# Reordering the residual addition on GPSIMD and the second layer norm's statistics on VectorE inside the attention pipeline

A Trainium2 kernel in raw Bass, reviewed for correctness before it was run.

## The reference

~~~python
import numpy as np
import jax
import jax.numpy as jnp
def _softmax(x, axis=-1):
    return jax.nn.softmax(x, axis=axis)
def _gelu(x):
    return jax.nn.gelu(x, approximate=True)
def _silu(x):
    return jax.nn.silu(x)
def _sigmoid(x):
    return jax.nn.sigmoid(x)
def _layernorm(x, axis=-1, eps=1e-05):
    m = jnp.mean(x, axis=axis, keepdims=True)
    v = jnp.var(x, axis=axis, keepdims=True)
    return (x - m) / jnp.sqrt(v + eps)
def _scatter_add(tgt, idx, src, axis=0):
    return tgt.at[idx].add(src)
def _segment_sum(src, seg, n):
    return jax.ops.segment_sum(src, seg, n)
kernel_name = 'mk_cond_seq_d2_seqx_r8_97dd11'
def setup_inputs(seed: int=0):
    np.random.seed(seed)
    _w = jnp.asarray
    def _rec_inputs():
        import jax
        import jax.numpy as jnp
        _rk = jax.random.key(seed)
        x = 1.648e-05 + 1 * jax.random.normal(jax.random.fold_in(_rk, 1), (16, 128, 144), jnp.float32)
        _lenS = 128 - jax.random.randint(jax.random.fold_in(_rk, 7), (16,), 0, max(1, 128 // 4) + 1, jnp.int32)
        _lenS2 = 128 - jax.random.randint(jax.random.fold_in(_rk, 8), (16,), 0, max(1, 128 // 4) + 1, jnp.int32)
        cond_1152 = 0.00914911 + 1.00357 * jax.random.normal(jax.random.fold_in(_rk, 11), (16, 144), jnp.float32)
        return (x, cond_1152)
    x, cond_1152 = _rec_inputs()
    def _L0_cond_setup():
        import jax, jax.numpy as jnp
        import numpy as np
        B, L, C = (8, 128, 144)
        H = 16
        D = C // H
        FF = int(C * 4.0)
        EPS = 1e-06
        def _layernorm(x):
            mu = jnp.mean(x, axis=-1, keepdims=True)
            var = jnp.mean(jnp.square(x - mu), axis=-1, keepdims=True)
            return (x - mu) * jax.lax.rsqrt(var + EPS)
        def _modulate(x, shift, scale):
            return x * (1.0 + scale) + shift
        def _attention(h, W_qkv, b_qkv, W_proj, b_proj):
            b, l, c = h.shape
            qkv = h @ W_qkv + b_qkv
            qkv = qkv.reshape(b, l, 3, H, D)
            q, k, v = (qkv[:, :, 0], qkv[:, :, 1], qkv[:, :, 2])
            scale = D ** (-0.5)
            scores = jnp.einsum('blhd,bmhd->bhlm', q * scale, k)
            attn = jax.nn.softmax(scores, axis=-1)
            o = jnp.einsum('bhlm,bmhd->blhd', attn, v).reshape(b, l, c)
            return o @ W_proj + b_proj
        key = jax.random.key(seed)
        ks = jax.random.split(key, 12)
        s = 0.02
        return {'x': jax.random.normal(ks[0], (B, L, C), jnp.float32), 'c': jax.random.normal(ks[1], (B, 1, C), jnp.float32), 'W_qkv': jax.random.normal(ks[2], (C, 3 * C), jnp.float32) * s, 'b_qkv': jnp.zeros((3 * C,), jnp.float32), 'W_proj': jax.random.normal(ks[3], (C, C), jnp.float32) * s, 'b_proj': jnp.zeros((C,), jnp.float32), 'W_fc1': jax.random.normal(ks[4], (C, FF), jnp.float32) * s, 'b_fc1': jnp.zeros((FF,), jnp.float32), 'W_fc2': jax.random.normal(ks[5], (FF, C), jnp.float32) * s, 'b_fc2': jnp.zeros((C,), jnp.float32), 'W_ada': jax.random.normal(ks[6], (C, 6 * C), jnp.float32) * s, 'b_ada': jnp.zeros((6 * C,), jnp.float32)}
    _L0_cond_all = _L0_cond_setup()
    _L0_cond_in = {k: v for k, v in _L0_cond_all.items() if k in ('W_qkv', 'b_qkv', 'W_proj', 'b_proj', 'W_fc1', 'b_fc1', 'W_fc2', 'b_fc2', 'W_ada', 'b_ada')}
    del _L0_cond_all
    def _L1_cond_setup():
        import jax, jax.numpy as jnp
        import numpy as np
        from jax.scipy.linalg import expm
        N, D, COND_DIM = (144, 64, 144)
        B, T = (16, 128)
        def _rotation(cond, W, b):
            v = jax.nn.silu(cond) @ W.T + b
            iu, ju = jnp.triu_indices(D, k=1)
            A = jnp.zeros((cond.shape[0], D, D), dtype=v.dtype)
            A = A.at[:, iu, ju].set(v).at[:, ju, iu].set(-v)
            return expm(A)
        key = jax.random.key(seed)
        k1, k2, k3, k4, k5 = jax.random.split(key, 5)
        x = jax.random.normal(k1, (B, T, N), dtype=jnp.float32)
        cond = jax.random.normal(k2, (B, COND_DIM), dtype=jnp.float32)
        P = jax.random.normal(k3, (N, D), dtype=jnp.float32)
        n_skew = D * (D - 1) // 2
        bound = 1.0 / np.sqrt(COND_DIM)
        W = jax.random.uniform(k4, (n_skew, COND_DIM), minval=-bound, maxval=bound, dtype=jnp.float32)
        b = jax.random.uniform(k5, (n_skew,), minval=-bound, maxval=bound, dtype=jnp.float32)
        return {'x': x, 'cond': cond, 'P': P, 'W': W, 'b': b}
    _L1_cond_all = _L1_cond_setup()
    _L1_cond_in = {k: v for k, v in _L1_cond_all.items() if k in ('P', 'W', 'b')}
    del _L1_cond_all
    return {'x': x, 'cond_1152': cond_1152, 'L0_cond_W_qkv': _L0_cond_in['W_qkv'], 'L0_cond_b_qkv': _L0_cond_in['b_qkv'], 'L0_cond_W_proj': _L0_cond_in['W_proj'], 'L0_cond_b_proj': _L0_cond_in['b_proj'], 'L0_cond_W_fc1': _L0_cond_in['W_fc1'], 'L0_cond_b_fc1': _L0_cond_in['b_fc1'], 'L0_cond_W_fc2': _L0_cond_in['W_fc2'], 'L0_cond_b_fc2': _L0_cond_in['b_fc2'], 'L0_cond_W_ada': _L0_cond_in['W_ada'], 'L0_cond_b_ada': _L0_cond_in['b_ada'], 'L1_cond_P': _L1_cond_in['P'], 'L1_cond_W': _L1_cond_in['W'], 'L1_cond_b': _L1_cond_in['b']}
def reference(x, cond_1152, L0_cond_W_qkv, L0_cond_b_qkv, L0_cond_W_proj, L0_cond_b_proj, L0_cond_W_fc1, L0_cond_b_fc1, L0_cond_W_fc2, L0_cond_b_fc2, L0_cond_W_ada, L0_cond_b_ada, L1_cond_P, L1_cond_W, L1_cond_b):
    import jax
    import jax.numpy as jnp
    def _L0_cond_ref(x, c, W_qkv, b_qkv, W_proj, b_proj, W_fc1, b_fc1, W_fc2, b_fc2, W_ada, b_ada):
        import jax, jax.numpy as jnp
        import numpy as np
        B, L, C = (8, 128, 144)
        H = 16
        D = C // H
        FF = int(C * 4.0)
        EPS = 1e-06
        def _layernorm(x):
            mu = jnp.mean(x, axis=-1, keepdims=True)
            var = jnp.mean(jnp.square(x - mu), axis=-1, keepdims=True)
            return (x - mu) * jax.lax.rsqrt(var + EPS)
        def _modulate(x, shift, scale):
            return x * (1.0 + scale) + shift
        def _attention(h, W_qkv, b_qkv, W_proj, b_proj):
            b, l, c = h.shape
            qkv = h @ W_qkv + b_qkv
            qkv = qkv.reshape(b, l, 3, H, D)
            q, k, v = (qkv[:, :, 0], qkv[:, :, 1], qkv[:, :, 2])
            scale = D ** (-0.5)
            scores = jnp.einsum('blhd,bmhd->bhlm', q * scale, k)
            attn = jax.nn.softmax(scores, axis=-1)
            o = jnp.einsum('bhlm,bmhd->blhd', attn, v).reshape(b, l, c)
            return o @ W_proj + b_proj
        ada = jax.nn.silu(c) @ W_ada + b_ada
        shift_msa, scale_msa, gate_msa, shift_mlp, scale_mlp, gate_mlp = jnp.split(ada, 6, axis=-1)
        h = _modulate(_layernorm(x), shift_msa, scale_msa)
        x = x + gate_msa * _attention(h, W_qkv, b_qkv, W_proj, b_proj)
        h = _modulate(_layernorm(x), shift_mlp, scale_mlp)
        mlp = jax.nn.gelu(h @ W_fc1 + b_fc1, approximate=True) @ W_fc2 + b_fc2
        x = x + gate_mlp * mlp
        return x
    def _L1_cond_ref(x, cond, P, W, b):
        import jax, jax.numpy as jnp
        import numpy as np
        from jax.scipy.linalg import expm
        N, D, COND_DIM = (144, 64, 144)
        B, T = (16, 128)
        def _rotation(cond, W, b):
            v = jax.nn.silu(cond) @ W.T + b
            iu, ju = jnp.triu_indices(D, k=1)
            A = jnp.zeros((cond.shape[0], D, D), dtype=v.dtype)
            A = A.at[:, iu, ju].set(v).at[:, ju, iu].set(-v)
            return expm(A)
        U, _ = jnp.linalg.qr(P)
        R = _rotation(cond, W, b)
        z = jnp.einsum('btn,nd->btd', x, U)
        z_rot = jnp.einsum('btd,bde->bte', z, R)
        x_rot = x + jnp.einsum('btd,nd->btn', z_rot - z, U)
        return x_rot
    x = _L0_cond_ref(x, cond_1152[:, None, :], L0_cond_W_qkv, L0_cond_b_qkv, L0_cond_W_proj, L0_cond_b_proj, L0_cond_W_fc1, L0_cond_b_fc1, L0_cond_W_fc2, L0_cond_b_fc2, L0_cond_W_ada, L0_cond_b_ada)
    x = _L1_cond_ref(x, cond_1152, L1_cond_P, L1_cond_W, L1_cond_b)
    return x
_drawn_inputs = setup_inputs
def setup_inputs(seed=0):
    import zlib
    import numpy as np
    out = dict(_drawn_inputs(seed))
    spreads = {'L0_cond_b_qkv': (0.0, 0.8),
     'L0_cond_b_proj': (0.0, 0.482),
     'L0_cond_b_fc1': (0.0, 0.8),
     'L0_cond_b_fc2': (0.0, 0.479),
     'L0_cond_b_ada': (0.0, 0.502)}
    factors = {'L0_cond_W_qkv': 8.0,
     'L0_cond_W_proj': 8.0,
     'L0_cond_W_fc1': 5.383,
     'L0_cond_W_fc2': 5.013}
    for name, (base, spread) in spreads.items():
        noise = np.random.default_rng([zlib.crc32(name.encode()), seed]).standard_normal(out[name].shape)
        drawn = base * np.exp(spread * noise) if base else spread * noise
        out[name] = jnp.asarray(drawn.astype(out[name].dtype))
    for name, factor in factors.items():
        out[name] = (out[name] * factor).astype(out[name].dtype)
    return out
~~~

## The kernel before

This version passed the check below.

Parts that the change does not touch are left out, as marked.

~~~python
from contextlib import ExitStack
from math import factorial
import concourse.bass as bass
from concourse import mybir
ALU = mybir.AluOpType
ACT = mybir.ActivationFunctionType
AX = mybir.AxisListType
F32 = mybir.dt.float32
BF16 = mybir.dt.bfloat16
I32 = mybir.dt.int32
class Links:
    def __init__(self, eng, sem, apart=None):
        self.eng, self.sem, self.base, self.n, self.apart = eng, sem, 0, 0, apart
    def link(self, ins):
        self.n += 1
        ins.then_inc(self.sem, 1)
        wait(self.eng, self.sem, self.base + self.n, self.apart)
    def mark(self, ins):
        self.n += 1
        ins.then_inc(self.sem, 1)
        return self.n
    def need(self, mark):
# ... lines 23 to 44 left out
def adaln_block_then_rotation(nc, x, cond, W_qkv, b_qkv, W_proj, b_proj, W_fc1, b_fc1, W_fc2, b_fc2,
                              W_ada, b_ada, P, W, bvec, gates_dram, out):
    B, L, C = x.shape
    H = 16
    D = C // H
    FF = W_fc1.shape[1]
    RD = P.shape[1]
    NSK = W.shape[0]
    EPS = 1e-6
    SCALE = float(D) ** -0.5
    C1, C2 = 128, C - 128
    K2 = C2 + 1
    SL = 32
    NC = B // 2
    FK = FF // 128
    FR = FF - 128 * FK
    NQ = B // 4
    WP = 126
    WK = NSK // WP
    N_ID, N_FILL, N_STACK = 7, 11, 4
    VS, VO = 48, 16
    SQ = 4
    DEG = 12
    THETA = 1.58
    XSQ = 12
    assert B >= 12 and DEG == 12 and L == 128 and NSK == RD * (RD - 1) // 2 and WP * WK == NSK and B % 2 == 0
    with ExitStack() as ctx:
        def sb(name, shape, dt=F32):
            return ctx.enter_context(nc.sbuf_tensor(name, shape, dt))
        def sem(name):
            return ctx.enter_context(nc.semaphore(name))
        banks = ctx.enter_context(nc.psum_tensor("banks", [128, 8, 512], F32))
# ... lines 77 to 112 left out
        QT, QM = sb("QT", [128, 4, 128]), sb("QM", [128, 4, 128])
        KT = [sb(f"KT{p}", [128, 4, 128]) for p in range(3)]
        V = [sb(f"V{p}", [128, H, VS]) for p in range(3)]
        E = sb("E", [128, 2, 4, 2, 128])
        Osb = sb("Osb", [128, 256])
        rsum = sb("rsum", [128, H])
        ON = sb("ON", [128, C])
# ... lines 120 to 134 left out
        ET = sb("ET", [RD, 2, RD])
        PT = sb("PT", [RD, C])
        Z = sb("Z", [128, 3 * RD])
# ... lines 138 to 192 left out
        s_rep, s_repP, s_mod2r = (sem(n) for n in ("s_rep", "s_repP", "s_mod2r"))
        def within(b, first, last):
            return not isinstance(b, int) or first <= b <= last
        def normalizing(b):
            return within(b, -2, B - 3)
        def prepares(b):
            return within(b, -1, B - 2)
        def scoring(b):
            return within(b, 0, B - 1)
        def weighing(b):
            return within(b, 1, B)
        def closing(b):
            return within(b, 2, B + 1)
        FIRST = 5
        STEPS = {}
# ... lines 208 to 214 left out
        ENTRIES, MATRIX, POWER, HALVES, ODD, SQUARE = 2, 4, 6, 9, 10, 11
# ... lines 216 to 224 left out
            sp.dma_start(cond_sb[:, :], cond).then_inc(s_ldc, 16)
            for p in range(2):
                sp.dma_start(p1[:, p, :], P[0:C1, :]).then_inc(s_ldP, 16)
                sp.dma_start(p2[:, p, :], P[C1:C, :]).then_inc(s_ldP, 16)
            wv = W.rearrange("(k p) c -> p k c", p=WP)
            xv = x.rearrange("b t c -> t b c")
            def load_x(n):
                sp.dma_start(x_all[:, 4 * n:4 * n + 4, :], xv[:, 4 * n:4 * n + 4, :]).then_inc(s_ldx[n], 16)
            load_x(0)
            for n in range(4):
                sp.dma_start(wskew[:, 4 * n:4 * n + 4, :], wv[:, 4 * n:4 * n + 4, :]).then_inc(s_ldw[n], 16)
            for n in range(1, 4):
                load_x(n)
            sp.wait_ge(k_pool, 8)
            sp.dma_start(wskT2[C2:K2, :], bvec.rearrange("(a n) -> a n", a=1)).then_inc(s_ldb, 16)
            sp.dma_start(wfc1a[:, :], W_fc1[0:C1, :]).then_inc(s_ldm, 16)
            sp.wait_ge(k_pad, 2)
            sp.dma_start(wfc1b[0:C2, :], W_fc1[C1:C, 128 * FK:FF]).then_inc(s_ldm, 16)
            sp.dma_start(wfc1b[C2:K2, :], b_fc1[128 * FK:FF].rearrange("(a n) -> a n", a=1)).then_inc(s_ldm, 16)
            for k in range(FK):
                cols = slice(128 * k, 128 * k + 128)
                sp.dma_start(wfc1r[32 * k:32 * k + C2, :], W_fc1[C1:C, cols]).then_inc(s_ldm, 16)
                sp.dma_start(wfc1r[32 * k + C2:32 * k + K2, :], b_fc1[cols].rearrange("(a n) -> a n", a=1)).then_inc(s_ldm, 16)
            sp.dma_start(wfc2a[:, :, :], W_fc2[0:128 * FK, :].rearrange("(k p) n -> p k n", p=128)).then_inc(s_ldm, 16)
            sp.wait_ge(k_fill, 5)
            for n in range(2):
                sp.dma_start(wfc2b[FR * n:FR * n + FR, n, :], W_fc2[128 * FK:FF, :]).then_inc(s_ldm, 16)
            sp.dma_start(bfc2[:, :], b_fc2.rearrange("(a n) -> a n", a=1).to_broadcast([128, C])).then_inc(s_ldm, 16)
            sp.wait_ge(k_fill, 6)
            sp.dma_start(wproj1[:, :], W_proj[0:C1, :]).then_inc(s_ldp, 16)
            sp.dma_start(wproj2[0:C2, :], W_proj[C1:C, :]).then_inc(s_ldp, 16)
            sp.dma_start(wproj2[C2:K2, :], b_proj.rearrange("(a n) -> a n", a=1)).then_inc(s_ldp, 16)
            sp.wait_ge(s_gsb, 1)
            sp.dma_start(gates_dram, gates_sb[:, :]).then_inc(s_gst, 16)
            sp.wait_ge(s_gst, 16)
            gd = gates_dram.rearrange("(a b) n -> a (b n)", a=1)
            sp.dma_start(gates[:, :, :].rearrange("p b n -> p (b n)"),
                         gd.to_broadcast([128, B * 2 * C])).then_inc(s_gld, 16)
            sp.wait_ge(k_fill, 8)
            for i in range(RD - 1):
                at = (RD - 1) * i - i * (i - 1) // 2 - i
                sp.wait_ge(s_v, min(4, (at + RD - 2) // 504 + 1))
                for p in range(2):
                    sp.dma_start(A0[64 * p + i:64 * p + i + 1, :, :], v[p:B:2, at:at + RD]).then_inc(s_win, 16)
            def store(n):
                sp.wait_ge(m_out, n + 1)
                sp.dma_start(out[2 * n:2 * n + 2, :, :].rearrange("b t c -> t b c"),
                             x_all[:, 2 * n:2 * n + 2, :]).then_inc(s_out, 16)
            for n in range(B // 2):
                store(n)
            sp.wait_ge(s_out, 16 * (B // 2))
        @block.gpsimd
        def _(pool):
            lk = Links(pool, o_pool, s_apart[0])
            link = lk.link
            made = {}
            def make(ins, done):
                made[done] = made.get(done, 0) + 1
                ins.then_inc(done, 1)
                pool.wait_ge(done, made[done])
            def diagonal(t, own=slice(0, 128)):
                size = t.shape[1]
                make(nc.gpsimd.affine_select(out=t, in_=zeros[own, 0:size], compare_op=ALU.not_equal, fill=1.0,
                                             base=0, pattern=[[-1, size]], channel_multiplier=1), k_id)
            def below_diagonal(t, own, fill):
                make(nc.gpsimd.affine_select(out=t, in_=zeros[own, 0:RD], compare_op=ALU.is_ge, fill=fill,
                                             base=0, pattern=[[1, RD]], channel_multiplier=-1), k_id)
            lo, hi = slice(0, 64), slice(64, 128)
            make(nc.gpsimd.memset(zeros[:, :], 0.0), k_zero)
            make(nc.gpsimd.memset(wqkv2[:, :], 0.0), k_pad)
            make(nc.gpsimd.memset(wfc1b[:, :], 0.0), k_pad)
            diagonal(ident[:, :])
            for own in (lo, hi):
                diagonal(eye2[own, :], own)
            for own in (lo, hi):
                below_diagonal(negmask[own, :], own, -1.0)
            for own in (lo, hi):
                make(nc.gpsimd.affine_select(out=upper[own, :], in_=zeros[own, 0:RD], compare_op=ALU.is_ge, fill=1.0,
                                             base=0, pattern=[[-1, RD]], channel_multiplier=1), k_id)
            assert made[k_id] == N_ID
            for t, value in ((hT2, 1.0), (qstk[0], 0.0), (qstk[1], 0.0), (kstk, 0.0), (V[0], 0.0), (V[1], 0.0), (V[2], 0.0),
                             (wskT2, 0.0)):
                nc.gpsimd.memset(t[...], value).then_inc(k_pool, 1)
            pool.wait_ge(k_pool, 7)
            nc.gpsimd.memset(kstk[:, :, D:D + 1], 1.0).then_inc(k_stack, 1)
            for p in range(3):
                nc.gpsimd.memset(V[p][:, :, VO + D:VO + D + 1], 1.0).then_inc(k_stack, 1)
            def inverse_roots(first, last, seen, n, done):
                wait(pool, seen, n, s_apart[0])
                var = mv[:, first:last, 1:2].rearrange("p b a -> p (b a)")
                link(nc.gpsimd.tensor_scalar(rstd[:, first:last], var, EPS, None, ALU.add))
                nc.gpsimd.tensor_tensor(rstd[:, first:last], rstd[:, first:last], mhalf[:, first:last],
                                        ALU.pow).then_inc(done, 1)
            pool.wait_ge(k_fill, 3)
            inverse_roots(0, 4, s_var1, 1, s_rstd1)
            def square_root(k):
                wait(pool, s_Gstep, k + 1)
                at = slice(k, k + 1)
                link(nc.gpsimd.tensor_tensor(root[:, at], rec[:, at], mhalf[:, 0:1], ALU.pow))
                nc.gpsimd.tensor_tensor(nroot2[:, at], root[:, at], mtwo[:, :], ALU.mult).then_inc(s_root, 1)
            def masked_column(k):
                wait(pool, s_Bstep, k)
                nc.gpsimd.tensor_tensor(zm[:, :], Z[:, k + 2 * RD:k + 2 * RD + 1], negmask[:, k:k + 1],
                                        ALU.mult).then_inc(s_zm, 1)
            def column_cleared(b):
                pool.wait_ge(s_qmT, b + 1)
                nc.gpsimd.memset(qstk[b % 2][:, :, D:D + 1], 0.0).then_inc(s_qz, 1)
            def added(b):
                pool.wait_ge(s_pr, b + 1)
                nc.gpsimd.tensor_tensor(x_all[:, b, :], x_all[:, b, :], tmp[:, :], ALU.add).then_inc(s_x1, 1)
            def scales_of_U():
                pool.wait_ge(s_Bstep, RD)
                nc.gpsimd.tensor_tensor(dG[:, :], Z[:, 0:RD], eye2[:, :], ALU.mult).then_inc(s_diag, 1)
                nc.gpsimd.tensor_tensor(dB[:, :], Z[:, 2 * RD:3 * RD], eye2[:, :], ALU.mult).then_inc(s_diag, 1)
                pool.wait_ge(s_dred, 2)
                link(nc.gpsimd.tensor_tensor(usc[:, 2:3], usc[:, 0:1], mhalf[:, 0:1], ALU.pow))
                link(nc.gpsimd.tensor_scalar(usc[:, 3:4], usc[:, 1:2], 0.0, -2.0, ALU.is_ge, ALU.mult))
                nc.gpsimd.tensor_scalar(usc[:, 0:1], usc[:, 3:4], 1.0, usc[:, 2:3], ALU.add, ALU.mult).then_inc(s_usc, 1)
            def attention(b):
                for q in range(4):
                    if STEPS.get((b, q), RD) < RD:
                        square_root(STEPS[b, q])
                        masked_column(STEPS[b, q])
                    if q == 3 and 0 <= b < 3:
                        inverse_roots(4 * b + 4, 4 * b + 8, s_var1, b + 2, s_rstd1)
                    if q == 0 and within(b, 1, B - 2):
                        column_cleared(b - 1)
                    if q == 0 and within(b, 3, B + 1):
                        added(b - 3)
                    if q == 3 and b == B + 1:
                        added(B - 1)
                    if q == 1 and b == B:
                        scales_of_U()
                        inverse_roots(0, B - 2, s_var2, 1, s_rstd2)
            for k in range(FIRST):
                square_root(k)
                masked_column(k)
            for b in range(0, B + 2):
                attention(b)
            inverse_roots(B - 2, B, s_var2, 2, s_rstd2)
            pool.wait_ge(s_gld, 16)
            pool.wait_ge(s_ldm, 16 * (7 + 2 * FK))
            pool.wait_ge(s_R, 1)
            gb = Dm[:, :, :].rearrange("p c n -> p (c n)")[:, 0:C]
            for b in range(B):
                wait(pool, m_x1b, b)
                nc.gpsimd.tensor_tensor(gb, bfc2[:, :], gates[:, b, C:2 * C], ALU.mult).then_inc(m_gb, 1)
                pool.wait_ge(m_gb, b + 1)
                pool.wait_ge(m_xn, 2 * b + 2)
                nc.gpsimd.tensor_tensor(x_all[:, b, :], x_all[:, b, :], gb, ALU.add).then_inc(m_x1b, 1)
        @block.scalar
        def _(act):
            lk = Links(act, o_act)
            link = lk.link
            act.dma_start(wada1[:, :], W_ada[0:C1, :]).then_inc(s_lda, 16)
            act.dma_start(wada2[0:C2, :], W_ada[C1:C, :]).then_inc(s_lda, 16)
            act.dma_start(wada2[C2:K2, :], b_ada.rearrange("(a n) -> a n", a=1)).then_inc(s_lda, 16)
            act.wait_ge(s_ldc, 16)
            nc.scalar.activation(sexp[:, :], cond_sb[:, :], ACT.Exp, scale=-1.0).then_inc(s_sil, 1)
            act.dma_start(wqkv1[:, :], W_qkv[0:C1, :]).then_inc(s_ldq, 16)
            act.wait_ge(k_pad, 1)
            act.dma_start(wqkv2[0:C2, :], W_qkv[C1:C, :]).then_inc(s_ldq, 16)
            act.dma_start(wqkv2[C2:K2, :], b_qkv.rearrange("(a n) -> a n", a=1)).then_inc(s_ldq, 16)
            def generator_weights(n):
                act.wait_ge(s_wTp, n + 1)
                nc.scalar.activation(wskT1[:, 504 * n:504 * n + 504], bank[2 * (n % 2)][:, 0:504], ACT.Copy).then_inc(s_wTd1, 1)
            def evacuated(M, bk, seen, n, done):
                act.wait_ge(seen, n)
                nc.scalar.activation(M[:, :, :].rearrange("p c n -> p (c n)"), bank[bk][:, :], ACT.Copy).then_inc(done, 1)
            def generator_entries(n):
                act.wait_ge(s_vP, n + 1)
                nc.scalar.activation(v[:, 1 + 504 * n:505 + 504 * n], bank[5 - n % 2][0:B, 0:504], ACT.Copy).then_inc(s_v, 1)
            def modulated(b):
                act.wait_ge(s_xnT, b + 1)
                wait(act, s_qkv, b)
                for t, m, n in ((hT1[:, :], mod1, C1), (hT2[0:C2, :], mod2, C2)):
                    nc.scalar.activation(t, bank[4][0:n, (0 if n == C1 else 128):(128 if n == C1 else 256)], ACT.Identity,
                                         bias=m[:, 0, b:b + 1], scale=m[:, 1, b:b + 1]).then_inc(s_hT, 1)
            def modulated_main(b):
                act.wait_ge(m_xnT, b + 1)
                wait(act, m_fc1, b // 4 - 1)
                nc.scalar.activation(hT1q[b // 4 % 2][:, 128 * (b % 4):128 * (b % 4) + 128], main_bank(b)[:, 0:128], ACT.Identity,
                                     bias=mod1[:, 2, b:b + 1], scale=mod1[:, 3, b:b + 1]).then_inc(m_hT, 1)
            def keys_copied(b):
                act.wait_ge(s_kT, b + 1)
                wait(act, s_ST, 2 * b - 4)
                nc.scalar.activation(KT[b % 3][:, :, :].rearrange("p j t -> p (j t)"), bank[5], ACT.Copy).then_inc(s_KT, 1)
            def queries_copied(b):
                act.wait_ge(s_qT, b + 1)
                wait(act, s_S, 2 * b)
                nc.scalar.activation(QT[:, :, :].rearrange("p j t -> p (j t)"), bank[4], ACT.Copy).then_inc(s_QT, 1)
            def queries_again(b):
                act.wait_ge(s_qmT, b + 1)
                wait(act, s_ST, 2 * b)
                nc.scalar.activation(QM[:, :, :].rearrange("p j t -> p (j t)"), bank[5], ACT.Copy).then_inc(s_QM, 1)
            def stacked(b):
                act.wait_ge(s_qkv, b + 1)
                wait(act, s_qmT, b - 1)
                wait(act, s_kT, b)
                def per_head(which):
                    return bank[4][:, C * which:C * which + C].rearrange("p (h d) -> p h d", h=H)
                nc.scalar.activation(qstk[b % 2][:, :, 0:D], per_head(0), ACT.Copy, scale=SCALE).then_inc(s_stk, 1)
                nc.scalar.activation(kstk[:, :, 0:D], per_head(1), ACT.Copy).then_inc(s_stk, 1)
                wait(act, s_pv, 2 * b - 4)
                nc.scalar.activation(V[b % 3][:, :, VO:VO + D], per_head(2), ACT.Copy).then_inc(s_V, 1)
            def exponentials(b, g):
                act.wait_ge(s_ST, 2 * b + g + 1)
                wait(act, s_pv, 2 * b - 1 + g)
                nc.scalar.activation(E[:, g, :, :, :].rearrange("p r j t -> p r (j t)"), scored(g), ACT.Exp).then_inc(s_E, 1)
            def attention(b):
                if weighing(b):
                    queries_again(b - 1)
                if prepares(b):
                    modulated(b + 1)
                if closing(b):
                    act.wait_ge(s_pv, 2 * b - 2)
                    wait(act, s_Ot, b - 2)
                    nc.scalar.activation(Osb[:, :], bank[6][:, 0:256], ACT.Copy).then_inc(s_O, 1)
                if prepares(b):
                    stacked(b + 1)
                if weighing(b):
                    exponentials(b - 1, 0)
                if only(b, B + 1):
                    modulated_main(0)
                    modulated_main(1)
                if prepares(b):
                    keys_copied(b + 1)
                    queries_copied(b + 1)
                if 0 <= b < ENTRIES:
                    generator_entries(2 * b)
                    generator_entries(2 * b + 1)
                if power(b):
                    evacuated((N1, N2, N3)[b - POWER], 5, s_Np, b - POWER + 1, s_N)
                if squaring(b):
                    evacuated(Xm, 5, s_Xp, b - SQUARE + 1, s_X)
                    evacuated(Ym, 4, s_Xp, b - SQUARE + 1, s_Y)
                if closing(b):
                    act.wait_ge(s_OnT, b - 1)
                    nc.scalar.activation(oT1[:, :], bank[5][:, 0:128], ACT.Copy).then_inc(s_oT, 1)
                    nc.scalar.activation(oT2[0:C2, :], bank[5][0:C2, 128:256], ACT.Copy).then_inc(s_oT, 1)
                if weighing(b):
                    exponentials(b - 1, 1)
                if only(b, B + 1):
                    modulated_main(2)
                    modulated_main(3)
            act.wait_ge(s_mod, 4)
            act.wait_ge(k_pool, 1)
            modulated(0)
            act.wait_ge(k_stack, N_STACK)
# ... lines 474 to 508 left out
        def _(dve):
            lk = Links(dve, o_dve)
            link = lk.link
            TT, TS, STT = nc.vector.tensor_tensor, nc.vector.tensor_scalar, nc.vector.scalar_tensor_tensor
# ... lines 513 to 665 left out
            def more_squarings_then_R():
                dve.wait_ge(s_flag, 1)
                dve.wait_ge(s_Y, 1 + SQ)
                dve.wait_ge(s_X, 1 + SQ)
                more_squarings = dve.value_load(flag[0:1, 0:1])
                with dve.If(more_squarings > 0):
                    with dve.Fori(0, XSQ) as i:
                        wait(dve, s_xsp, i + 1)
                        take, keep = mstep[:, :], nsc[:, :]
                        o = over[:, :, bass.ds(i, 1)].rearrange("p c a -> p (c a)")
                        TS(take, o, 0.0, None, ALU.is_gt).then_inc(s_xd, 1)
                        TS(keep, o, 0.0, None, ALU.is_equal).then_inc(s_xd, 1)
                        wait(dve, s_xd, 8 * i + 2)
                        tb, kb = (t.rearrange("p (c a) -> p c a", a=1).to_broadcast([128, NC, RD]) for t in (take, keep))
                        for M, bk, T in ((Xm, 4, A0), (Ym, 5, Dm)):
                            TT(T[:, :, :], bank[bk][:, :].rearrange("p (c n) -> p c n", c=NC), tb, ALU.mult).then_inc(s_xd, 1)
                            TT(M[:, :, :], M[:, :, :], kb, ALU.mult).then_inc(s_xd, 1)
                        wait(dve, s_xd, 8 * i + 6)
                        TT(flat(Xm), flat(Xm), flat(A0), ALU.add).then_inc(s_xd, 1)
                        TT(flat(Ym), flat(Ym), flat(Dm), ALU.add).then_inc(s_xd, 1)
                        wait(dve, s_xd, 8 * i + 8)
                        dve.sem_inc(s_xs, 1)
                TT(Xm[:, :, :], Xm[:, :, :], eye_c, ALU.subtract).then_inc(s_R, 1)
            def normalized(b):
                wait(dve, s_xnT, b)
                dve.wait_ge(s_rstd1, b // 4 + 1)
                TS(xn[:, :], x_all[:, b, :], mv[:, b, 0:1], rstd[:, b:b + 1], ALU.subtract, ALU.mult).then_inc(s_xn, 1)
            def normalized_again(b):
                wait(dve, m_xnT, b - 3)
                TS(xnq[:, b % 4, :], x_all[:, b, 0:C1], mv[:, b, 0:1], rstd[:, b:b + 1],
                   ALU.subtract, ALU.mult).then_inc(m_xn, 1)
                TS(xrq[:, b % 4, :, 0:C2], x_all[:, b:b + 1, C1:C].to_broadcast([128, FK, C2]), mv[:, b, 0:1], rstd[:, b:b + 1],
                   ALU.subtract, ALU.mult).then_inc(m_xn, 1)
            def modulated_rest(b):
                dve.wait_ge(m_xnT, b + 1)
                wait(dve, m_fc1, b // 4 - 1)
                TS(hT2q[b // 4 % 2][:, 128 * (b % 4):128 * (b % 4) + 128], rest_bank(b)[:, 0:128], mod2r[:, 1, b:b + 1],
                   mod2r[:, 0, b:b + 1], ALU.mult, ALU.add).then_inc(m_h2, 1)
            def eliminations(k):
                G, B = k < RD, k > 0
                if B:
                    j, jp = bass.ds(k - 1, 1), bass.ds(k - 1 + 2 * RD, 1)
                    bkk = bank[7][:, jp]
                    dve.wait_ge(s_Brow, k)
                if G:
                    kk = bass.ds(k, 1)
                    dve.wait_ge(s_Grow, k + 1)
                    got_rec = lk.mark(nc.vector.reciprocal(rec[:, kk], bank[7][:, kk]))
                if B:
                    wait(dve, s_zm, k)
                    got_c = lk.mark(STT(c[:, :], bkk, cG[:, j], zm[:, :], ALU.mult, ALU.subtract))
                    wait(dve, s_root, k)
                    got_sign = lk.mark(TS(cB[:, :], bkk, 0.0, nroot2[:, j], ALU.is_ge, ALU.mult))
                if G:
                    lk.need(got_rec)
                    got_cG = lk.mark(TS(cG[:, kk], Z[:, kk], rec[:, kk], negmask[:, kk], ALU.mult, ALU.mult))
                if B:
                    lk.need(got_sign)
                    got_pivot = lk.mark(STT(w[:, :], cB[:, :], root[:, j], bkk, ALU.add, ALU.subtract))
                if G:
                    lk.need(got_cG)
                    STT(Z[:, 0:2 * RD], bank[7][:, 0:2 * RD], cG[:, kk], Z[:, 0:2 * RD],
                        ALU.mult, ALU.add).then_inc(s_Gstep, 1)
                if B:
                    lk.need(got_pivot)
                    link(nc.vector.reciprocal(w[:, :], w[:, :]))
                    link(STT(cB[:, :], c[:, :], w[:, :], cG[:, j], ALU.mult, ALU.add))
                    STT(Z[:, 2 * RD:3 * RD], bank[7][:, 2 * RD:3 * RD], cB[:, :], Z[:, 2 * RD:3 * RD],
                        ALU.mult, ALU.add).then_inc(s_Bstep, 1)
            def gated(b):
                dve.wait_ge(s_proj, b + 1)
                wait(dve, s_x1, b)
                TT(tmp[:, :], bank[6][:, 256:256 + C], gates[:, b, 0:C], ALU.mult).then_inc(s_pr, 1)
            def statistics(b):
                dve.wait_ge(s_x1, b + 1)
                nc.vector.bn_stats(stats[:, b, :], x_all[:, b, :]).then_inc(s_st1, 1)
            def divided(b):
                dve.wait_ge(s_Ot, b + 1)
                wait(dve, s_OnT, b)
                slots = bank[6][:, 256:512].rearrange("p (h s) -> p h s", h=H)
                link(nc.vector.reciprocal(rsum[:, :].rearrange("p (h a) -> p h a", a=1), slots[:, :, D:D + 1]))
                TT(ON[:, :].rearrange("p (h d) -> p h d", h=H), slots[:, :, 0:D],
                   rsum[:, :].rearrange("p (h a) -> p h a", a=1).to_broadcast([128, H, D]), ALU.mult).then_inc(s_on, 1)
            def variances(first, last):
                dve.wait_ge(s_st1, last)
                for b in range(first, last):
                    ins = nc.vector.bn_aggr(mv[:, b, :], stats[:, b, :])
                ins.then_inc(s_var2, 1)
            def transposed_E():
                dve.wait_ge(s_ETp, 1)
                for p in range(2):
                    nc.vector.tensor_copy(ET[:, p, :], bank[4][0:RD, 512 - RD:512]).then_inc(s_ET, 1)
                dve.wait_ge(s_diag, 2)
                nc.vector.tensor_reduce(usc[:, 0:1], dG[:, :], AX.X, ALU.add).then_inc(s_dred, 1)
                nc.vector.tensor_reduce(usc[:, 1:2], dB[:, :], AX.X, ALU.add).then_inc(s_dred, 1)
            def scaled_UT():
                dve.wait_ge(s_UTp, 1)
                dve.wait_ge(s_usc, 1)
                TS(UT[:, :], bank[4][:, 0:C], usc[:, 0:1], None, ALU.mult).then_inc(s_UT, 1)
                TS(UTr[:, :, :], bank[4][0:RD, C - 32:C].rearrange("p (a n) -> p a n", a=1).to_broadcast([RD, 4, 32]),
                   usc[0:RD, 0:1], None, ALU.mult).then_inc(s_UT, 1)
            def U_copied():
                dve.wait_ge(s_Up, 1)
                nc.vector.tensor_copy(U1[:, :], bank[4][:, 0:RD]).then_inc(s_U, 1)
                for j in range(4):
                    TS(U2m[:, j, :], bank[4][:, RD:2 * RD], group[:, j:j + 1], None, ALU.mult).then_inc(s_U, 1)
            def maximum(b, g):
                dve.wait_ge(s_S, 2 * b + g + 1)
                wait(dve, s_qmT, b - 1)
                nc.vector.tensor_reduce(qstk[b % 2][:, 8 * g:8 * g + 8, D:D + 1].rearrange("p (j r) a -> p r (j a)", r=4),
                                        scored(g).rearrange("p r (j m) -> p r j m", j=2),
                                        AX.X, ALU.max, negate=True).then_inc(s_max, 1)
            def attention(b):
                for q in range(4):
                    if scoring(b) and q % 2 == 0:
                        maximum(b, q // 2)
                    if q == 2 and b == ODD:
                        exponential(0)
                    if (b, q) in STEPS:
                        eliminations(STEPS[b, q])
                    if q == 0 and within(b, 3, B + 1):
                        statistics(b - 3)
                    if q == 1 and b == B + 1:
                        modulated_rest(0)
                    if q == 1 and closing(b):
                        divided(b - 2)
                    if q == 1 and b == B + 1:
                        modulated_rest(1)
                    if q == 2 and normalizing(b):
                        normalized(b + 2)
                    if q == 3 and b == B + 1:
                        modulated_rest(2)
                    if q == 3 and closing(b):
                        gated(b - 2)
                    if q == 3 and b == B + 1:
                        statistics(B - 1)
                    if q == 0 and b == B:
                        variances(0, B - 2)
                        transposed_E()
                    if q == 1 and b == B:
                        scaled_UT()
                    if q == 3 and b == B:
                        U_copied()
                        dve.wait_ge(s_rstd2, 1)
                        dve.wait_ge(s_mod2r, 2)
                        for j in range(4):
                            normalized_again(j)
                    if q == 2 and b == B + 1:
                        more_squarings_then_R()
                    if q == 3 and b == B + 1:
                        variances(B - 2, B)
                        modulated_rest(3)
                    if b == POWER + 1:
                        first_power(q)
                    if b == POWER + 2:
                        second_power(q)
                    if q == 0 and b == HALVES:
                        third_power()
                    if q >= 2 and b == HALVES:
                        halves_joined(q - 2)
                    if q == 2 and b == ODD:
                        exponential(1)
                    if q == 1 and 0 <= b < 3:
                        moments(b + 1)
                    if q == 3 and b == 1:
                        identities()
                    if q == 2 and b == 2:
                        replicas(0)
                    if q == 3 and b == 2:
                        replicas(1)
                    if q == 3 and b == 3:
                        triangles()
                    if q >= 2 and b == MATRIX:
                        generator(q - 2)
                    if q == 0 and b == MATRIX + 1:
                        generator(2)
                    if q >= 2 and b == MATRIX + 1:
                        scaled(q - 2)
                    if q == 0 and b == POWER:
                        scaled(2)
                    if q >= 2 and b == POWER:
                        any_over(q - 2)
                    if q == 3 and b == 1:
                        dve.wait_ge(s_gld, 16)
            moments(0)
            modulations(0, bank[6])
            eliminations(0)
            normalized(0)
            modulations(1, bank[3])
            eliminations(1)
            gates_copied()
            normalized(1)
            generator_weights(0)
            generator_weights(1)
            eliminations(2)
            generator_weights(2)
            eliminations(3)
            generator_weights(3)
            eliminations(4)
            for b in range(0, B + 2):
                attention(b)
            def products_evacuated():
                dve.wait_ge(s_Mp, 1)
                for n in range(4):
                    nc.vector.tensor_copy(M_all[:, 2 * n:2 * n + 2, :].rearrange("p s c -> p (s c)"),
                                          bank[n][:, 0:2 * C]).then_inc(s_M, 1)
            def x2_made(b):
                dve.wait_ge(m_fc2, b + 1)
                TT(tmp[:, :], bank[5 + b % 2][:, 0:C], gates[:, b, C:2 * C], ALU.mult).then_inc(m_tmp, 1)
                dve.wait_ge(m_tmp, b + 1)
                dve.wait_ge(m_x1b, b + 1)
                TT(x_all[:, b, :], tmp[:, :], x_all[:, b, :], ALU.add).then_inc(m_x2, 1)
                dve.wait_ge(m_x2, b + 1)
                nc.vector.tensor_copy(x2r[:, b // 4, b % 4, :], x_all[:, b, C - 32:C]).then_inc(m_x2r, 1)
            def x2T_rest_evacuated(Q):
                dve.wait_ge(m_x2T, Q + 1)
                wait(dve, m_z, Q)
                nc.vector.tensor_copy(xT2q[:, :], bank[1][:, 0:128]).then_inc(m_xT2, 1)
            def rotated_added(Q):
                dve.wait_ge(m_rot, Q + 1)
                for n in range(2):
                    two = x_all[:, 4 * Q + 2 * n:4 * Q + 2 * n + 2, :].rearrange("p b c -> p (b c)")
                    TT(two, two, bank[3 + n][:, 0:2 * C], ALU.add).then_inc(m_out, 1)
            products_evacuated()
            dve.wait_ge(s_rstd2, 2)
            for Q in range(NQ):
                if Q + 1 < NQ:
                    if Q == 0:
                        for j in range(4):
                            normalized_again(4 + j)
                    for j in range(4):
                        modulated_rest(4 * Q + 4 + j)
                if Q + 2 < NQ:
                    for j in range(2):
                        normalized_again(4 * Q + 8 + j)
                for j in range(4):
                    if Q >= 1:
                        x2_made(4 * Q - 4 + j)
                    if Q + 2 < NQ and j < 2:
                        normalized_again(4 * Q + 10 + j)
            for j in range(4):
# ... lines 907 to 1375 left out
_INS = ["x", "cond_1152", "L0_cond_W_qkv", "L0_cond_b_qkv", "L0_cond_W_proj", "L0_cond_b_proj", "L0_cond_W_fc1",
        "L0_cond_b_fc1", "L0_cond_W_fc2", "L0_cond_b_fc2", "L0_cond_W_ada", "L0_cond_b_ada", "L1_cond_P", "L1_cond_W",
        "L1_cond_b"]
def kernel(**inputs):
# ... lines 1380 to 1385 left out
    for name in _INS:
        a = _np.ascontiguousarray(inputs[name])
        arrays[f"in_{name}_dram"] = a
        args.append(nc.dram_tensor(f"in_{name}_dram", a.shape, _mybir.dt.from_np(a.dtype), kind="ExternalInput").ap())
    B, L, C = inputs["x"].shape
    args.append(nc.dram_tensor("gates_dram", (B, 2 * C), _mybir.dt.float32, kind="Internal").ap())
    args.append(nc.dram_tensor("out_dram", (B, L, C), _mybir.dt.float32, kind="ExternalOutput").ap())
# ... lines 1393 to 1396 left out
~~~

## The change

The change takes the residual update out from behind the QR elimination helpers. GPSIMD performs `added(b - 3)` at the head of each trip, as soon as the gated projection of the previous trip is ready. VectorE takes `statistics(b - 3)` one quarter later, after the elimination at `q == 1`, so that it no longer stalls at `q == 0` on a GPSIMD addition that has just begun. The arithmetic is unchanged; only the place of two steps in their engines' queues moves.

~~~diff
--- before.py
+++ after.py
@@ -341,17 +341,17 @@
                 link(nc.gpsimd.tensor_scalar(usc[:, 3:4], usc[:, 1:2], 0.0, -2.0, ALU.is_ge, ALU.mult))
                 nc.gpsimd.tensor_scalar(usc[:, 0:1], usc[:, 3:4], 1.0, usc[:, 2:3], ALU.add, ALU.mult).then_inc(s_usc, 1)
             def attention(b):
                 for q in range(4):
+                    if q == 0 and within(b, 3, B + 1):
+                        added(b - 3)
                     if STEPS.get((b, q), RD) < RD:
                         square_root(STEPS[b, q])
                         masked_column(STEPS[b, q])
                     if q == 3 and 0 <= b < 3:
                         inverse_roots(4 * b + 4, 4 * b + 8, s_var1, b + 2, s_rstd1)
                     if q == 0 and within(b, 1, B - 2):
                         column_cleared(b - 1)
-                    if q == 0 and within(b, 3, B + 1):
-                        added(b - 3)
                     if q == 3 and b == B + 1:
                         added(B - 1)
                     if q == 1 and b == B:
                         scales_of_U()
@@ -782,9 +782,9 @@
                     if q == 2 and b == ODD:
                         exponential(0)
                     if (b, q) in STEPS:
                         eliminations(STEPS[b, q])
-                    if q == 0 and within(b, 3, B + 1):
+                    if q == 1 and within(b, 3, B + 1):
                         statistics(b - 3)
                     if q == 1 and b == B + 1:
                         modulated_rest(0)
                     if q == 1 and closing(b):
~~~

## The check

The check is the build for the chip, then a run in the instruction-level simulator with its race detector on. The run must end, and the outputs must be finite and agree with the reference within bounds. The ways it can end:

A. it passes
B. a data race: two accesses to the same memory (SBUF, PSUM or DRAM) that nothing orders, a PSUM bank conflict among them
C. a semaphore race: a wait that different increments can meet, or an increment or clear that is not ordered with a wait and can change what the wait sees
D. deadlock or hang: instructions wait on each other for ever, whether the build finds the cycle, the simulator stops, or the run times out
E. NaN or inf turns up in an output or on the way
F. wrong values: finite, but they differ from the reference by more than the check allows
G. a read of memory that was never written or still holds another tile's data, or an access out of bounds
H. the build refuses the kernel: no space, an operand or instruction that the hardware rules do not allow, or a check of the builder such as low-precision accumulation
I. the chip stops the program with an error

## The review, before the run

Sizes: B = 16, so `for b in range(0, B + 2): attention(b)` is a Python loop over trips 0 to 17. Each engine executes its queue in order, and a `wait_ge` holds everything behind it.

**GPSIMD: `added(b - 3)` moved to the head of `q == 0`.**
- It waits `s_pr >= b - 2`. VectorE raises that in `gated(b - 3)`, at `q == 3` of its trip b - 1.
- VectorE's eliminations up to that point need only the roots and masked columns of earlier slots, which GPSIMD issues before trip b. No cycle is visible.
- Where slot (b, 0) exists, `square_root` already waited for the elimination at (b, 0). That elimination follows `gated(b - 3)` on VectorE, so the earlier addition adds no new kind of wait.
- `tmp`: VectorE writes it and GPSIMD reads it after `s_pr`. The rewrite is held by `wait(dve, s_x1, b)`. Safe.
- `x_all[:, b, :]`: the earlier reader `normalized` is on VectorE ahead of `gated`, so `s_pr` covers it. The later reader `statistics` waits `s_x1 >= b + 1`. Safe.
- `zm`, `root`, `nroot2`: the waits on `s_Bstep` and `s_Gstep` are untouched. `column_cleared` still waits `s_qmT`. Safe.

**VectorE: `statistics(b - 3)` moved from `q == 0` to `q == 1`.**
- Its operands remain guarded by `dve.wait_ge(s_x1, b + 1)`, and each `stats[:, b, :]` slice is its own. No new overlap arises there.
- The consumer is `variances(first, last)`, which begins `dve.wait_ge(s_st1, last)`. It is called under `if q == 0 and b == B:` as `variances(0, B - 2)`, and that call did not move.

**Counting `s_st1` at trip 16, `q == 0`:**
- The wait asks for B - 2 = 14.
- Before the change, trips 3 to 16 each ran `statistics` at `q == 0`, ahead of `variances` in the body. That gave `statistics(0)` to `statistics(13)`, exactly 14 increments.
- After the change, trips 3 to 15 give `statistics(0)` to `statistics(12)`, 13 increments. `statistics(13)` belongs to trip 16 at `q == 1`, behind the wait in the same queue.
- VectorE therefore waits for 14 while the only instruction that could supply the fourteenth increment stands behind that wait. `added(13)` on GPSIMD can raise `s_x1` to 14, but that does not help.

**Could hidden code supply another increment?** Part of the VectorE code is not shown, `moments` included. In the earlier version `variances(0, B - 2)` ran in the same quarter as `statistics(13)`, and its `bn_aggr` read the slice just written. Only `s_st1 >= 14` ordered that pair. Any extra increment would have let the wait pass early and left the read unordered, yet that version passed with the race detector on. The shown counts also match exactly: 14 for the first call and 16 for `variances(B - 2, B)`. The Trainium skill's "Debugging Trainium Hangs" lists an unsatisfiable semaphore wait among the usual causes of kernel hangs.

**Consequences.** `s_var2` never rises and `transposed_E` never runs. GPSIMD stops in `scales_of_U` or at `inverse_roots(0, B - 2, s_var2, 1, s_rstd2)`. No output is stored, because the stores wait on `m_out`.

**Rest of the tail.** In trip 17, `statistics(14)` at `q == 1` and `statistics(15)` at `q == 3` both precede `variances(14, 16)`, so that call would be satisfied if it were reached.

**Other kinds of fault.** Shapes, dtypes, PSUM banks and arithmetic are unchanged. Nothing ahead of trip 16 loses an ordering edge, so no race should be reported first. The semaphore is raised and waited on by the same engine in program order, which makes this a wait that cannot be met rather than an ambiguous one.

Least trusted place: `variances(0, B - 2)` at `q == 0 and b == B`, against the new position of `statistics(B - 3)`.

Chances: A 2%, B 2%, C 1%, D 93%, E 0.5%, F 0.5%, G 0.5%, H 0.3%, I 0.2%.

Forecast: D

## The result

The version deadlocked.

~~~text
DeadlockException: Deadlock detected!
simulate(): machine quiescent with 28 timeline(s) still parked — deadlock:
  core 0 I-1445: parked on SemWait { wait: SyncWait { sync_type: semaphore, id: 193, ant_name: Some("s_OnT"), wait_mode: sem_ge_imm, wait_value: Some(15), wait_reg: None }, receive_overhead_ns: 8 }
  core 0 I-1446: parked on DeviceAcquire { device: Engine { engine: Activation, component: WAIT_STAGE }, role: OTHER, parts: DeviceParts { mask: 65535, mode: 0 } }
  core 0 I-1448: parked on DeviceAcquire { device: Engine { engine: Activation, component: WAIT_STAGE }, role: OTHER, parts: DeviceParts { mask: 65535, mode: 0 } }
  core 0 I-283: parked on SemWait { wait: SyncWait { sync_type: semaphore, id: 233, ant_name: Some("m_out"), wait_mode: sem_ge_imm, wait_value: Some(1), wait_reg: None }, receive_overhead_ns: 0 }
  core 0 I-3255: parked on SemWait { wait: SyncWait { sync_type: semaphore, id: 198, ant_name: Some("s_st1"), wait_mode: sem_ge_imm, wait_value: Some(14), wait_reg: None }, receive_overhead_ns: 7 }
  core 0 I-3256: parked on DeviceAcquire { device: Engine { engine: DVE, component: WAIT_STAGE }, role: OTHER, parts: DeviceParts { mask: 65535, mode: 0 } }
  core 0 I-3257: parked on DeviceAcquire { device: Engine { engine: DVE, component: WAIT_STAGE }, role: OTHER, parts: DeviceParts { mask: 65535, mode: 0 } }
  core 0 I-3258: parked on DeviceAcquire { device: Engine { engine: DVE, component: WAIT_STAGE }, role: OTHER, parts: DeviceParts { mask: 65535, mode: 0 } }
  core 0 I-3259: parked on DeviceAcquire { device: Engine { engine: DVE, component: WAIT_STAGE }, role: OTHER, parts: DeviceParts { mask: 65535, mode: 0 } }
  core 0 I-3260: parked on DeviceAcquire { device: Engine { engine: DVE, component: WAIT_STAGE }, role: OTHER, parts: DeviceParts { mask: 65535, mode: 0 } }
  core 0 I-3261: parked on DeviceAcquire { device: Engine { engine: DVE, component: WAIT_STAGE }, role: OTHER, parts: DeviceParts { mask: 65535, mode: 0 } }
  core 0 I-3262: parked on DeviceAcquire { device: Engine { engine: DVE, component: WAIT_STAGE }, role: OTHER, parts: DeviceParts { mask: 65535, mode: 0 } }
  core 0 I-3263: parked on DeviceAcquire { device: Engine { engine: DVE, component: WAIT_STAGE }, role: OTHER, parts: DeviceParts { mask: 65535, mode: 0 } }
  core 0 I-3267: parked on DeviceAcquire { device: Engine { engine: DVE, component: ISSUE_QUEUE }, role: OTHER, parts: DeviceParts { mask: 65535, mode: 0 } }
  core 0 I-5860: parked on SemWait { wait: SyncWait { sync_type: semaphore, id: 19
~~~

## The repair

A later version passed the same check. Against the failing version:

~~~diff
--- before.py
+++ after.py
@@ -343,31 +343,32 @@
             def attention(b):
                 for q in range(4):
                     if q == 0 and within(b, 3, B + 1):
                         added(b - 3)
                     if STEPS.get((b, q), RD) < RD:
                         square_root(STEPS[b, q])
                         masked_column(STEPS[b, q])
                     if q == 3 and 0 <= b < 3:
                         inverse_roots(4 * b + 4, 4 * b + 8, s_var1, b + 2, s_rstd1)
+                    if q == 1 and b in (8, 12, 16):
+                        inverse_roots(b - 8, b - 4, s_var2, b // 4 - 1, s_rstd2)
                     if q == 0 and within(b, 1, B - 2):
                         column_cleared(b - 1)
                     if q == 3 and b == B + 1:
                         added(B - 1)
                     if q == 1 and b == B:
                         scales_of_U()
-                        inverse_roots(0, B - 2, s_var2, 1, s_rstd2)
             for k in range(FIRST):
                 square_root(k)
                 masked_column(k)
             for b in range(0, B + 2):
                 attention(b)
-            inverse_roots(B - 2, B, s_var2, 2, s_rstd2)
+            inverse_roots(B - 4, B, s_var2, 4, s_rstd2)
             pool.wait_ge(s_gld, 16)
             pool.wait_ge(s_ldm, 16 * (7 + 2 * FK))
             pool.wait_ge(s_R, 1)
             gb = Dm[:, :, :].rearrange("p c n -> p (c n)")[:, 0:C]
             for b in range(B):
                 wait(pool, m_x1b, b)
                 nc.gpsimd.tensor_tensor(gb, bfc2[:, :], gates[:, b, C:2 * C], ALU.mult).then_inc(m_gb, 1)
                 pool.wait_ge(m_gb, b + 1)
                 pool.wait_ge(m_xn, 2 * b + 2)
@@ -686,18 +687,19 @@
                         wait(dve, s_xd, 8 * i + 8)
                         dve.sem_inc(s_xs, 1)
                 TT(Xm[:, :, :], Xm[:, :, :], eye_c, ALU.subtract).then_inc(s_R, 1)
             def normalized(b):
                 wait(dve, s_xnT, b)
                 dve.wait_ge(s_rstd1, b // 4 + 1)
                 TS(xn[:, :], x_all[:, b, :], mv[:, b, 0:1], rstd[:, b:b + 1], ALU.subtract, ALU.mult).then_inc(s_xn, 1)
             def normalized_again(b):
                 wait(dve, m_xnT, b - 3)
+                dve.wait_ge(s_rstd2, b // 4 + 1)
                 TS(xnq[:, b % 4, :], x_all[:, b, 0:C1], mv[:, b, 0:1], rstd[:, b:b + 1],
                    ALU.subtract, ALU.mult).then_inc(m_xn, 1)
                 TS(xrq[:, b % 4, :, 0:C2], x_all[:, b:b + 1, C1:C].to_broadcast([128, FK, C2]), mv[:, b, 0:1], rstd[:, b:b + 1],
                    ALU.subtract, ALU.mult).then_inc(m_xn, 1)
             def modulated_rest(b):
                 dve.wait_ge(m_xnT, b + 1)
                 wait(dve, m_fc1, b // 4 - 1)
                 TS(hT2q[b // 4 % 2][:, 128 * (b % 4):128 * (b % 4) + 128], rest_bank(b)[:, 0:128], mod2r[:, 1, b:b + 1],
                    mod2r[:, 0, b:b + 1], ALU.mult, ALU.add).then_inc(m_h2, 1)
@@ -794,32 +796,32 @@
                     if q == 2 and normalizing(b):
                         normalized(b + 2)
                     if q == 3 and b == B + 1:
                         modulated_rest(2)
                     if q == 3 and closing(b):
                         gated(b - 2)
                     if q == 3 and b == B + 1:
                         statistics(B - 1)
                     if q == 0 and b == B:
-                        variances(0, B - 2)
                         transposed_E()
                     if q == 1 and b == B:
                         scaled_UT()
                     if q == 3 and b == B:
                         U_copied()
-                        dve.wait_ge(s_rstd2, 1)
                         dve.wait_ge(s_mod2r, 2)
                         for j in range(4):
                             normalized_again(j)
                     if q == 2 and b == B + 1:
                         more_squarings_then_R()
+                    if q == 3 and b in (7, 11, 15):
+                        variances(b - 7, b - 3)
                     if q == 3 and b == B + 1:
-                        variances(B - 2, B)
+                        variances(B - 4, B)
                         modulated_rest(3)
                     if b == POWER + 1:
                         first_power(q)
                     if b == POWER + 2:
                         second_power(q)
                     if q == 0 and b == HALVES:
                         third_power()
                     if q >= 2 and b == HALVES:
                         halves_joined(q - 2)
@@ -881,19 +883,18 @@
                 dve.wait_ge(m_x2T, Q + 1)
                 wait(dve, m_z, Q)
                 nc.vector.tensor_copy(xT2q[:, :], bank[1][:, 0:128]).then_inc(m_xT2, 1)
             def rotated_added(Q):
                 dve.wait_ge(m_rot, Q + 1)
                 for n in range(2):
                     two = x_all[:, 4 * Q + 2 * n:4 * Q + 2 * n + 2, :].rearrange("p b c -> p (b c)")
                     TT(two, two, bank[3 + n][:, 0:2 * C], ALU.add).then_inc(m_out, 1)
             products_evacuated()
-            dve.wait_ge(s_rstd2, 2)
             for Q in range(NQ):
                 if Q + 1 < NQ:
                     if Q == 0:
                         for j in range(4):
                             normalized_again(4 + j)
                     for j in range(4):
                         modulated_rest(4 * Q + 4 + j)
                 if Q + 2 < NQ:
                     for j in range(2):
~~~

## Which parts matter

Each of these was run through the same check:

- the repair without its part at lines 809 to 809 (from `dve.wait_ge(s_rstd2, 1)`) of the failing version: passed the check
- the repair without its part at lines 358 to 358 (from `inverse_roots(0, B - 2, s_var2, 1, s_rstd2)`) of the failing version: failed with a data race ("RaceCondition: Single-core race (core 0) / READ(rstd) without proper synchronization with prior op WRITE(rstd) which is Pool instruction #268, but this READ is only synchronized with Pool instructions through #266. / Prior Instruction I-828 :  PL TensorTensor wait:S[o_pool]>=74 out=[dt.float32@rstd_set:[[16, 128], [1, 14]]] in=[dt.float32@rstd_set:[[16, 128], [1, 14]], dt.float32@mhalf_set:[[16, 128], [1, 14]]] op=AluOpType.pow  update:S[s_rstd2]++1")
- the repair without its part at lines 364 to 695 (from `inverse_roots(B - 2, B, s_var2, 2, s_rstd2)`) of the failing version: failed with a data race ("RaceCondition: Single-core race (core 0) / WRITE(mv) without proper synchronization with prior op READ(mv) which is Pool instruction #269, but this WRITE is only synchronized with Pool instructions through #268. / Prior Instruction I-830 :  PL TensorScalarPtr wait:S[s_var2]>=2 out=[dt.float32@rstd_set+14:[[16, 128], [1, 2]]] in=[dt.float32@mv_set+29:[[32, 128], [2, 2]], 0.000001] op0=AluOpType.add reverse0=False op1=AluOpType.bypass reverse1=False apply_transpose=False is_tensor_scalar_addr=False is_scalar_tensor_tensor=False is_tensor_tensor_scan=False ")
- only the part of the repair at lines 352 to 352 (from `if q == 0 and within(b, 1, B - 2):`) of the failing version: deadlocked, as before
- only the part of the repair at lines 358 to 358 (from `inverse_roots(0, B - 2, s_var2, 1, s_rstd2)`) of the failing version: deadlocked, as before
- only the part of the repair at lines 364 to 695 (from `inverse_roots(B - 2, B, s_var2, 2, s_rstd2)`) of the failing version: deadlocked, as before

## Why

**The fault.** Two places in VectorE's `attention(b)` are tied by a count, and only one of them moved. The change turned `if q == 0 and within(b, 3, B + 1):` above `statistics(b - 3)` into `if q == 1 ...`. The call `variances(0, B - 2)` stayed under `if q == 0 and b == B:`.

With B = 16, `variances(0, 14)` opens with `dve.wait_ge(s_st1, last)`, a wait for 14. Each `statistics` call adds one to `s_st1`.

- Before the change, trips 3 to 16 each ran `statistics` at `q == 0`, above `variances` in the loop body. That gave 14 increments.
- After it, only trips 3 to 15 run ahead of the wait. That gives 13.

**Code order.** In VectorE's queue the waiter comes first, in trip 16 at `q == 0`. The supplier of the fourteenth increment, `statistics(13)`, comes later, in trip 16 at `q == 1`. The waiter holds back its own supplier. In the source text the `statistics` line still stands above the `variances` line, but it acts one pass of `for q in range(4)` later.

**The message.** I-3255 is parked on `s_st1` with `wait_value: Some(14)`, which matches `variances(0, 14)`. The entries on DVE's WAIT_STAGE and ISSUE_QUEUE are VectorE work held in that engine. ScalarE is parked on `s_OnT` at 15, which is `act.wait_ge(s_OnT, b - 1)` in trip 16. VectorE's `divided(14)` stands at `q == 1` of that trip, also behind the wait. The SP queue waits for `m_out` at 1, in `store(0)`.

**What removes it.** The repair drops `variances(0, B - 2)` and runs `variances(b - 7, b - 3)` at `q == 3` of trips 7, 11 and 15. The waits become 4, 8 and 12, against 5, 9 and 13 increments already issued in order. `variances(B - 4, B)` waits for 16 after `statistics(14)` and `statistics(15)`. This is a cure: every wait on `s_st1` in the code shown has the increments it asks for ahead of it. No run takes the `variances` lines alone. All three runs of a single other part kept `variances(0, B - 2)`, and all three deadlocked.

**What follows from the new batches.** `s_var2` and `s_rstd2` now rise four times, so GPSIMD's calls must match.

- Keeping `inverse_roots(0, B - 2, s_var2, 1, s_rstd2)` gave a race on `rstd`. I-828 writes 14 columns, the size of that old call, and the read was not ordered after it.
- Leaving out the part at lines 364 to 695 gave a race on `mv`. I-830 waits only for `s_var2` at 2 and reads two entries from offset 29. Those are the variances of batches 14 and 15, which by the code `variances(12, 16)` writes later. That part also holds the new wait in `normalized_again`, and the run does not separate the two.
- The new GPSIMD calls for trips 8, 12 and 16 are needed by count, because `normalized_again` waits up to `s_rstd2` = 4. Leaving them out was not run.

**What has nothing to do with it.** Deleting `dve.wait_ge(s_rstd2, 1)` is optional: the repair passed without that deletion. Deleting `dve.wait_ge(s_rstd2, 2)` was not run by itself. By the code, the new wait in `normalized_again` covers it. GPSIMD's earlier `added(b - 3)` and the `q == 1` place of `statistics` both remain in the passing version.

**Not settled.** Whether a smaller repair would do is open. One candidate splits at B - 3 instead of B - 2 in both `variances` and both `inverse_roots` calls (not run). The tool text breaks off, so the waits of the remaining engines are not all visible.

## On a chip

The chip would hang too: the wait and the remaining suppliers in the code shown, `statistics(13)` to `statistics(15)`, are in one VectorE queue, the suppliers behind the wait, and the Trainium skill's "PSUM — Partial Sum Buffer" describes that queue as strict FIFO. The stores wait on `m_out`, so the output would not be written, and by "Debugging Trainium Hangs" such a run outlives the execution timeout. This rests on the code and those pages; no chip run is shown.

## The review in hindsight

The forecast and the cause were right. The deciding step was the count at trip 16: "After the change, trips 3 to 15 give `statistics(0)` to `statistics(12)`, 13 increments", set against a wait for 14 placed ahead of `statistics(13)` in the same queue. The tool reported exactly that wait and value.

The review also closed the doubt about lines left out. It argued that a spare increment would have left `bn_aggr` unordered after the last `bn_stats` in the version that passed.

One consequence was stated too loosely: "GPSIMD stops in `scales_of_U` or at `inverse_roots(0, B - 2, s_var2, 1, s_rstd2)`." GPSIMD cannot reach that `inverse_roots`. `scales_of_U` runs first and holds `pool.wait_ge(s_dred, 2)`. VectorE raises `s_dred` in `transposed_E`, which follows the stuck `variances`. This does not touch the forecast.

## What to carry to other kernels

When a step that increments a semaphore moves later in an engine's queue, find every wait on that semaphore and recount the increments that stand ahead of it, above all in the last trips where a consumer asks for nearly all of them. In a loop unrolled over phases, go by the phase number first and the order of lines second. When a batch boundary then moves, change every call that shares it: in the runs above, leaving GPSIMD's old call or the part with its old tail call turned the deadlock into a data race.
